# A change to a kernel

A Trainium2 kernel in raw Bass. Each change is traced through the code before it is run; then its result is given, and at the end why.

## The inputs

From the reference program:

~~~python
kernel_name = 'mk_audio_tower_d1_tok_audfeat512_r4_d1804e'
~~~

The reference program's inputs, by name, type and shape:

~~~text
x: float32 [32, 750, 128]
L0_tok_q_w: float32 [128, 128]
L0_tok_q_b: float32 [128]
L0_tok_k_w: float32 [128, 128]
L0_tok_k_b: float32 [128]
L0_tok_v_w: float32 [128, 128]
L0_tok_v_b: float32 [128]
L0_tok_o_w: float32 [128, 128]
L0_tok_o_b: float32 [128]
L0_tok_ln1_g: float32 [128]
L0_tok_ln1_b: float32 [128]
L0_tok_f1_w: float32 [128, 512]
L0_tok_f1_b: float32 [512]
L0_tok_f2_w: float32 [512, 128]
L0_tok_f2_b: float32 [128]
L0_tok_ln2_g: float32 [128]
L0_tok_ln2_b: float32 [128]
L0_tok_conv_w: float32 [128, 128, 3]
L0_tok_conv_b: float32 [128]
L0_attn_norm_w: float32 [128]
L0_attn_W_in: float32 [128, 256]
L0_attn_conv_w: float32 [128, 1, 4]
L0_attn_conv_b: float32 [128]
L0_attn_W_dt: float32 [128, 128]
L0_attn_b_dt: float32 [128]
L0_attn_W_B: float32 [128, 32]
L0_attn_W_C: float32 [128, 32]
L0_attn_W_out: float32 [128, 128]
L0_attn_log_A: float32 [128]
L0_attn_D_param: float32 [128]
L0_attn_W_ffn1: float32 [128, 256]
L0_attn_W_ffn2: float32 [256, 128]
L0_attn_W_merge: float32 [256, 128]
L0_ffn_switch_w: float32 [16, 128]
L0_ffn_switch_b: float32 [16]
L0_ffn_expert_w: float32 [16, 128, 128]
L0_ffn_expert_b: float32 [16, 128]
~~~

## The kernel

This version passes the check below. Parts that the changes do not touch are left out, as marked.

~~~python
from contextlib import ExitStack
import numpy as np
import concourse.bass as bass
from concourse import mybir
F32 = mybir.dt.float32
BF16 = mybir.dt.bfloat16
ALU = mybir.AluOpType
ACT = mybir.ActivationFunctionType
AX = mybir.AxisListType
B, L, D = 32, 750, 128
H, HD = 8, 16
LC, NL = 125, 6
# ... lines 13 to 15 left out
QC, NC = 120, 10
PQ = 2 * KTOP
F, NF = 512, 4
T, NT = 375, 3
DS = 32
E = 16
# ... lines 22 to 28 left out
ACW = F1B + NF
# ... lines 30 to 32 left out
def later(count):
    return not isinstance(count, int) or count > 0
class Steps:
    def __init__(self, clip, per_clip, before=0):
        self.base, self.n, self.per_clip = clip * per_clip, before, per_clip
    def next(self):
        self.n += 1
        return self.base + self.n
    def end(self):
        assert self.n == self.per_clip, self.n
def build(nc, x, w, out):
    ctx = ExitStack()
    with ctx:
# ... lines 46 to 53 left out
        ps = ctx.enter_context(nc.psum_tensor("ps", [128, 8, 512], F32))
# ... lines 55 to 79 left out
        ew_t = sb("ew_t", [128, E * 128])
        eb = sb("eb", [E, 128])
        sb_row = sb("sb_row", [128, E])
# ... lines 83 to 99 left out
        sw_rows = setup_sb("sw_rows", [E, 128])
        ew_raw = setup_sb("ew_raw", [128, E, 128])
# ... lines 102 to 109 left out
        with nc.Block() as block:
            @block.sync
            def _(sp):
                def load(dst, src):
                    sp.dma_start(dst, src).then_inc(s_w, 16)
# ... lines 115 to 128 left out
                load(sb_row[:, :], w["switch_b"].rearrange("(a e) -> a e", a=1).broadcast_to([128, E]))
            @block.gpsimd
            def _(pool):
                chain = [0]
                def made(ins):
                    ins.then_inc(s_const, 1)
# ... lines 135 to 151 left out
                for h in range(1, H):
# ... lines 153 to 155 left out
                    made(pool.tensor_tensor(place_of[:, :], place_of[:, :], step, ALU.add))
# ... lines 157 to 164 left out
                made(pool.tensor_scalar(pair_scale[:, :], pair_mask[:, :], HD ** -0.5, None, ALU.mult))
# ... lines 166 to 173 left out
                made(pool.iota(tiebreak[:, :], pattern=[[-1, E]], base=E, channel_multiplier=0,
# ... lines 175 to 177 left out
            def _(pe):
# ... lines 179 to 186 left out
                pe.transpose(ps[:, 0, 64:64 + E], sw_rows[:, :], ident[0:E, 0:E])
                for k in range(NF):
                    pe.transpose(ps[:, 3, 128 * k:128 * k + 128], f2w[:, k, :], ident[:, :])
                for e in range(E):
# ... lines 191 to 202 left out
            def _(dve):
# ... lines 204 to 209 left out
                dve.tensor_copy(sw_t[:, :], ps[:, 0, 64:64 + E]).then_inc(s_copied, 1)
# ... lines 211 to 225 left out
        with ExitStack() as part, nc.Block() as block:
# ... lines 227 to 239 left out
            def _(sp):
                def load(j, k):
                    if later(j - 1):
                        sp.wait_ge(s_xt, j - 1)
                    sp.dma_start(xin[:, k], x[bass.ds(j, 1)].rearrange("a (c p) d -> p (a c) d", p=LC))\
                      .then_inc(s_in[k], 16)
                def store(j, k):
                    sp.wait_ge(s_nc, j + 1)
                    sp.dma_start(norms_d[bass.ds(H * j, H), :].rearrange("h (n l) -> h n l", n=2), nrm[:, k])\
# ... lines 249 to 251 left out
                with sp.Fori(1, B // 2) as i:
# ... lines 253 to 255 left out
                for k in range(2):
                    store(B - 2 + k, k)
                for k in range(2):
                    sp.wait_ge(s_no[k], 16 * (B // 2))
            @block.tensor
            def _(pe):
                def turn_x(j, k, i):
                    pe.wait_ge(s_in[k], 16 * i + 16)
                    if later(j):
# ... lines 265 to 269 left out
                def queries(j, k):
                    pe.wait_ge(s_xc, j + 1)
                    if later(j):
# ... lines 273 to 276 left out
                def norms(j, k):
                    pe.wait_ge(s_sq, j + 1)
                    if later(j):
# ... lines 280 to 293 left out
                with pe.Fori(1, B // 2 - 1) as i:
                    pair(i)
                pair(B // 2 - 1, more=False)
            @block.scalar
            def _(act):
                def pair(i):
                    for k in range(2):
                        act.wait_ge(s_q, 2 * i + k + 1)
                        if later(2 * i + k - 1):
# ... lines 303 to 305 left out
                with act.Fori(1, B // 2) as i:
                    pair(i)
            @block.vector
            def _(dve):
                def copy_x(j, k):
                    dve.wait_ge(s_xt, j + 1)
                    if later(j - 1):
                        dve.wait_ge(s_q, j - 1)
                    dve.tensor_copy(xt[:, k], ps[:, 0:2, 0:LH]).then_inc(s_xc, 1)
                def copy_norms(j, k, i):
                    dve.wait_ge(s_n, j + 1)
                    if later(16 * i):
# ... lines 318 to 327 left out
                with dve.Fori(1, B // 2 - 1) as i:
                    pair(i)
                pair(B // 2 - 1, more=False)
        with ExitStack() as part, nc.Block() as block:
            work = part.enter_context(nc.sbuf_tensor("k_work", [128, RG, L], F32))
            mask = part.enter_context(nc.sbuf_tensor("k_mask", [128, RG, L], F32))
            count = part.enter_context(nc.sbuf_tensor("k_count", [128, RG, L], F32))
# ... lines 335 to 348 left out
            def _(sp):
                sp.dma_start(work[:, :, :], norms_d.rearrange("(g p) l -> p g l", p=128)).then_inc(s_l, 16)
                sp.wait_ge(s_p16, RG)
                sp.dma_start(place_d.rearrange("(g p) l -> p g l", p=128), place16[:, :, :]).then_inc(s_ps, 16)
                sp.wait_ge(s_ps, 16)
            @block.vector
            def _(dve):
                dve.wait_ge(s_l, 16)
                def find(i, g):
                    if later(i):
                        dve.wait_ge(s_r[g], i)
                    if not isinstance(i, int):
                        dve.sem_inc(s_seen, 1)
                    dve.max(top8[:, g, :], work[:, g, :]).then_inc(s_m[g], 1)
                def remove(i, g):
                    dve.wait_ge(s_m[g], i + 1)
                    if not isinstance(i, int):
                        dve.sem_inc(s_seen, 1)
# ... lines 367 to 389 left out
                for g in range(RG):
                    dve.wait_ge(s_k, g + 1)
                    dve.tensor_tensor_scan(count[:, g, :], mask[:, g, :], mask[:, g, :], 0.0, ALU.add, ALU.max)\
                       .then_inc(s_k, 1)
                for g in range(RG):
                    dve.wait_ge(s_k, RG + g + 1)
                    dve.tensor_tensor(place[:, g, :], count[:, g, :], mask[:, g, :], ALU.mult).then_inc(s_k, 1)
# ... lines 397 to 412 left out
def layers(nc, part, v):
    ps, ident, center, mean, vec = v["ps"], v["ident"], v["center"], v["mean"], v["vec"]
# ... lines 415 to 447 left out
    res = sb("res", [128, 2, LH])
    cen = sb("cen", [128, 2, LH])
    hid = cen
    bsq = sb("bsq", [128, 2, LH])
# ... lines 452 to 457 stand in the diff
    xn = sb("xn", [128, T])
    xp = sb("xp", [128, T + 3])
    c_ = sb("c", [128, T])
    xs_sz = sb("xs_sz", [128, 2, T])
# ... lines 462 to 470 left out
    sct = sb("sct", [LC, NT, 128])
    bt = sb("bt", [DS, T])
    ct = sb("ct", [DS, T])
    gm = sb("gm", [LC, NT, T])
    hn = sb("hn", [128, T])
    xf = sb("xf", [128, T])
    lg = sb("lg", [LC, NT, E])
    ex = sb("ex", [LC, NT, E])
    key = sb("key", [LC, NT, E])
    oh = sb("oh", [LC, NT, E])
    oh16 = sb("oh16", [LC, NT, E], BF16)
    cnt = sb("cnt", [LC, NT, E])
    m3 = sb("m3", [LC, 8, NT])
    wgt = sb("wgt", [LC, NT, E])
    wt = bt[0:E, :]
    run = sb("run", [LC, E])
    base = sct
    acc = sb("acc", [LC, NT, 128])
# ... lines 489 to 493 left out
        spread_ready spread_done ao_ready x_kept res_ready a_dve pool_seen zeroed""")
    sB = sems("""center1 cen1 squared1 var1 rstd1 hid1 f1_done ff_act ff_dve center2 cen2 squared2 var2 rstd2
        hid2 fused_ready conv_done pooled_ready h_ready b_dve b_act""")
    sC = sems("""c_center c_squared c_var c_rstd u_ready xn_ready xs_done z_proj xp_ready th_z sz_ready g_done g_ready
# ... lines 498 to 504 stand in the diff
        while q < QC * (c + 1):
            h = q // KTOP
            n = min(KTOP * (h + 1), QC * (c + 1)) - q
            runs.append((c, q - QC * c, n, h))
            q += n
    def turns(turn, eng, extra=0):
# ... lines 511 to 513 left out
        with eng.Fori(3, B - 1) as i:
            turn(i, i - 1, i - 2)
        turn(B - 1, B - 2, B - 3, more=False)
        turn(None, B - 1, B - 2)
        turn(None, None, B - 1)
    with nc.Block() as block:
        @block.sync
        def _(sp):
            def load_x(a):
                if later(a):
                    sp.wait_ge(sA["x_turned"], a)
                sp.dma_start(xin[:, :, :], x[bass.ds(a, 1)].rearrange("a (c p) d -> p (a c) d", p=LC))\
                  .then_inc(sA["x_loaded"], 16)
            def load_places(a):
                if later(a):
                    sp.wait_ge(sA["spread_done"], a)
                for c, p, n, h in runs:
                    src = place_d[bass.ds(H * a, H), :].rearrange("(a h) l -> h a l", a=2)[h:h + 1]
                    sp.dma_start(spread[p:p + n, c::NC // 2, :], src.broadcast_to([n, 2, L]))\
                      .then_inc(sA["place_loaded"], 16)
            def turn(a, b, c, more=True):
                if a is not None and more:
# ... lines 536 to 542 stand in the diff
            load_places(0)
            turns(turn, sp)
            sp.wait_ge(sC["stored"], 16 * B)
        @block.gpsimd
        def _(pool):
            for one in (blk, fused, xp, run):
                pool.memset(one[:, :], 0.0).then_inc(sA["zeroed"], 1)
            def picks(a):
                pool.wait_ge(sA["place_ready"], a + 1)
                if later(a):
                    pool.wait_ge(sA["gathered"], a)
                if not isinstance(a, int):
                    pool.sem_inc(sA["pool_seen"], 1)
# ... lines 556 to 559 left out
                    last.then_inc(sA["pick_ready"], 1)
            def keep_x(a):
                pool.wait_ge(sA["xt_ready"], a + 1)
                if later(a):
                    pool.wait_ge(sB["center1"], a)
# ... lines 565 to 575 stand in the diff
        def _(pe):
            pe.wait_ge(sA["zeroed"], 4)
            def turn_x(a):
                pe.wait_ge(sA["x_loaded"], 16 * a + 16)
                if later(a):
# ... lines 581 to 585 left out
            def keys(a):
                pe.wait_ge(sA["xt_ready"], a + 1)
                if later(a):
# ... lines 589 to 626 left out
            def turn_probs(a, c):
                pe.wait_ge(sA["prob_ready"], NC * a + c + 1)
                if c == 0:
                    pe.wait_ge(sA["mo_ready"], a + 1)
                    if later(2 * a - 2):
# ... lines 632 to 664 left out
            def center1(b):
                pe.wait_ge(sA["res_ready"], b + 1)
                if later(b):
# ... lines 668 to 687 left out
            def narrow(b, n):
# ... lines 689 to 691 left out
                for k in range(NF):
                    last = pe.matmul(ps[:, 4 + n, 0:LH], f2c[:, k, :], ff[:, k, n, :], start=False,
                                     stop=(k == NF - 1))
                if n == 1:
                    last.then_inc(sB["center2"], 1)
# ... lines 697 to 703 left out
            def product(bank, lhs, rhs, done=None, rows=128, start=True, stop=True):
                last = pe.matmul(ps[0:rows, bank, 0:T], lhs, rhs, start=start, stop=stop)
                if done:
                    last.then_inc(sC[done], 1)
# ... lines 708 to 715 stand in the diff
                    product(6, center[:, :], hn[:, :], "c_center")
            def c_variance(c, k):
                pe.wait_ge(sC["c_squared"], 3 * c + k + 1)
                product(7, mean[:, :], csq[:, :], "c_var")
# ... lines 720 to 723 left out
            def c_widen(a, c):
                if a is None:
                    pe.wait_ge(sA["ao_ready"], B)
# ... lines 727 to 731 left out
            def time_steps(c):
# ... lines 733 to 735 left out
                product(7, w_bc[:, :], xs, "bc_done", rows=2 * DS)
# ... lines 737 to 745 left out
            def turn_scaled(c):
                pe.wait_ge(sC["gm_ready"], c + 1)
                pe.wait_ge(sC["scl_ready"], c + 1)
                for k in range(NT):
                    last = pe.transpose(ps[0:LC, 6, 128 * k:128 * k + 128], dtx[:, LC * k:LC * k + LC], ident[:, :])
                last.then_inc(sC["scl_turned"], 1)
            def scan_sum(c):
                pe.wait_ge(sC["sct_ready"], c + 1)
                for k in range(NT):
                    last = pe.matmul(ps[:, 7, LC * k:T], sct[:, k, :], gm[:, k, LC * k:T], start=(k == 0),
                                     stop=(k == NT - 1), skip_group_check=True)
# ... lines 757 to 762 left out
            def logits(c):
                pe.wait_ge(sC["xf_ready"], c + 1)
                pe.wait_ge(sC["c_rstd"], 3 * c + 3)
                for k in range(NT):
                    last = pe.matmul(ps[0:LC, 7, 384 + E * k:384 + E * k + E], xf[:, LC * k:LC * k + LC], sw_t[:, :],
                                     start=True, stop=True)
                last.then_inc(sC["logit_done"], 1)
                for k in range(NT):
# ... lines 771 to 773 left out
            def counts(c):
                pe.wait_ge(sC["oh_ready"], c + 1)
                for k in range(NT + 1):
                    for m in range(min(k + 1, NT)):
                        last = pe.matmul(ps[0:LC, 7, 384 + E * k:384 + E * k + E],
                                         (causal16 if m == k else ones16)[:, :], oh16[:, m, :],
                                         start=(m == 0), stop=(m == min(k, NT - 1)))
                last.then_inc(sC["cnt_done"], 1)
            def turn_weights(c):
                pe.wait_ge(sC["wgt_ready"], c + 1)
                for k in range(NT):
                    last = pe.transpose(ps[0:E, 7, LC * k:LC * k + LC], wgt[:, k, :], ident[0:LC, 0:LC])
                last.then_inc(sC["wt_done"], 1)
            def own_rows(c):
                pe.wait_ge(sC["wt_ready"], c + 1)
                for k in range(NT):
# ... lines 790 to 792 left out
                last.then_inc(sC["base_done"], 1)
            def experts(c, k):
                for n in range(4):
                    if k == 0 and n == 0:
# ... lines 797 to 804 stand in the diff
                A, Bb, C = a is not None, b is not None, c is not None
                if C: c_center(c, 0)
                if Bb: center1(b)
                if A: keys(a)
# ... lines 809 to 812 left out
                if Bb: variance(b, 1)
# ... lines 814 to 817 left out
                if Bb: widen(b, 0)
                if A: scores(a, 1); turn_probs(a, 0)
                if Bb: widen(b, 1)
                if C: time_steps(c)
                if A: scores(a, 2); turn_probs(a, 1)
                if Bb: widen(b, 2)
# ... lines 824 to 826 left out
                if Bb: widen(b, 3)
# ... lines 828 to 831 left out
                if Bb: narrow(b, 0)
                if A: scores(a, 7); turn_probs(a, 6)
                if C: block_out(c)
                if Bb: narrow(b, 1)
# ... lines 836 to 838 left out
                if Bb: variance(b, 2)
# ... lines 840 to 842 left out
                if A: attend(a)
                if C: counts(c)
                if A: attend_out(a)
                if Bb: conv(b, 0)
# ... lines 847 to 854 stand in the diff
                if C: experts(c, 2)
            turn_x(0)
            turns(turn, pe)
        @block.scalar
        def _(act):
            act.wait_ge(sA["zeroed"], 4)
            A_SETS = "natural_log_exp_and_others", "gelu_and_others"
            def copy_x(a):
                act.wait_ge(sA["x_turned"], a + 1)
                if later(a):
                    act.wait_ge(sA["x_kept"], a)
                act.activation(xt[:, :, :], ps[:, 0:2, 0:LH], ACT.Copy).then_inc(sA["xt_ready"], 1)
# ... lines 867 to 869 left out
            def copy_queries(a):
                act.wait_ge(sA["qv_done"], a + 1)
                act.activation(qtok[:, :, :].rearrange("p (b c) d -> p b c d", b=3),
                               ps[0:LC, 0:3, :].rearrange("p b (c n) -> p b c n", c=2)[:, :, :, 0:128],
                               ACT.Copy).then_inc(sA["q_ready"], 1)
# ... lines 875 to 881 left out
            def copy_probs(a, c):
                act.wait_ge(sA["prob_turned"], NC * a + c + 1)
                act.activation(probt[:, 3:6, QC * c:QC * c + QC],
                               ps[0:LC, 3, 0:3 * QC].rearrange("p (c q) -> p c q", c=3), ACT.Copy)\
                   .then_inc(sA["probt_act"], 1)
            def z_high(a):
                act.wait_ge(sA["z_ready"], a + 1)
                act.activation(zpart[0][:, :, :], z[:, :, :], ACT.Copy).then_inc(sA["z_parts"], 1)
            def z_middle(a):
                act.wait_ge(sA["z_res"], a + 1)
                act.activation(zpart[1][:, :, :], z[:, :, :], ACT.Copy).then_inc(sA["z_parts"], 1)
            def attention_out(a):
                act.wait_ge(sA["spread_done"], a + 1)
                if later(a):
# ... lines 896 to 902 left out
            def deviation(b, k, steps):
                act.wait_ge(sB[f"var{k}"], b + 1)
                act.activation(bsq[:, :, :], ps[:, 4:6, 0:LH], ACT.Ln, bias=eps5[:, 0:1])\
                   .then_inc(sB["b_act"], 1)
                act.wait_ge(sB["b_act"], steps.next())
# ... lines 908 to 913 stand in the diff
                act.wait_ge(sB["pooled_ready"], b + 1)
                if later(b):
                    act.wait_ge(sC["hn_ready"], b)
                act.activation(hb[:, :], pooled[:, :], ACT.Relu, bias=col("conv_b")).then_inc(sB["h_ready"], 1)
# ... lines 918 to 924 left out
            def c_deviation(c, k, steps):
                act.wait_ge(sC["c_var"], 3 * c + k + 1)
                act.activation(csq[:, :], ps[:, 7, 0:T], ACT.Ln, bias=(eps6 if k == 1 else eps5)[:, 0:1])\
                   .then_inc(sC["c_act"], 1)
                act.wait_ge(sC["c_act"], steps.next())
                act.activation(csq[:, :], csq[:, :], ACT.Exp, scale=-0.5).then_inc(sC["c_rstd"], 1)
            def gates(c):
                act.wait_ge(sC["xs_done"], c + 1)
                act.activation(xp[:, 3:T + 3], ps[:, 6, 0:T], ACT.Copy).then_inc(sC["xp_ready"], 1)
# ... lines 934 to 938 left out
                act.activation(sz, ps[:, 7, 0:T], ACT.Tanh, scale=0.5).then_inc(sC["th_z"], 1)
                act.wait_ge(sC["c_ready"], c + 1)
                act.activation(xs, c_[:, :], ACT.Tanh, scale=0.5).then_inc(sC["th_c"], 1)
                act.preload_act_table_set("natural_log_exp_and_others")
            def softplus(c):
# ... lines 944 to 946 left out
                act.activation(ee_ep[:, :], ee_ep[:, :], ACT.Exp, scale=-1.0).then_inc(sC["e_ready"], 1)
                act.wait_ge(sC["bc_done"], c + 1)
                act.activation(bt[:, :], ps[0:DS, 7, 0:T], ACT.Copy).then_inc(sC["bt_ready"], 1)
                act.activation(ct[:, :], ps[DS:2 * DS, 7, 0:T], ACT.Copy).then_inc(sC["ct_ready"], 1)
# ... lines 951 to 953 left out
            def decays(c):
                act.wait_ge(sC["cum_ready"], c + 1)
                act.activation(t2_en[:, :], w1_cum[:, :], ACT.Exp, scale=-1.0).then_inc(sC["en_ready"], 1)
                act.activation(ee_ep[:, :], w1_cum[:, :], ACT.Exp).then_inc(sC["ep_ready"], 1)
            def copy_scaled(c):
                act.wait_ge(sC["scl_turned"], c + 1)
                act.activation(sct[:, :, :], ps[0:LC, 6, 0:384].rearrange("p (c d) -> p c d", c=NT), ACT.Copy)\
                   .then_inc(sC["sct_ready"], 1)
            def route_exp(c):
                act.wait_ge(sC["lg_ready"], c + 1)
                act.activation(ex[:, :, :], lg[:, :, :], ACT.Exp).then_inc(sC["ex_ready"], 1)
# ... lines 965 to 970 stand in the diff
                   .then_inc(sC["base_ready"], 1)
            def turn(a, b, c, more=True):
                A, Bb, C = a is not None, b is not None, c is not None
                act.preload_act_table_set("natural_log_exp_and_others")
                bsteps = Steps(b, 2) if Bb else None
                csteps = Steps(c, 3) if C else None
                if C: c_square(c, 0)
                if Bb: squares(b, 1)
                if A: copy_keys(a)
                if C: c_deviation(c, 0, csteps)
                if C: c_square(c, 1)
                if A: copy_queries(a)
                if C: c_deviation(c, 1, csteps)
                if Bb: deviation(b, 1, bsteps)
                if C: gates(c)
                if A: exps(a, 0)
                if Bb: rectify(b, 0)
                if A: exps(a, 1); copy_probs(a, 0)
                if Bb: rectify(b, 1)
                if C: softplus(c)
                if A: exps(a, 2); copy_probs(a, 1)
                if Bb: rectify(b, 2)
# ... lines 993 to 996 left out
                if Bb: rectify(b, 3)
# ... lines 998 to 1002 left out
                if Bb: squares(b, 2)
                if A: copy_probs(a, 7)
                if C: c_square(c, 2)
                if A: exps(a, 9); copy_probs(a, 8)
                if C: c_deviation(c, 2, csteps)
                if A: copy_probs(a, 9)
                if Bb: deviation(b, 2, bsteps)
# ... lines 1010 to 1020 stand in the diff
            copy_x(0)
            turns(turn, act)
        @block.vector
        def _(dve):
            dve.wait_ge(sA["zeroed"], 4)
            def copy_places(a):
                if later(NL * a):
                    dve.wait_ge(sA["pick_ready"], NL * a)
                dve.tensor_copy(place[:, :, :], place_t[:, :, bass.ds(H * a, H)]).then_inc(sA["place_ready"], 1)
            def take_mean(a, steps):
                dve.wait_ge(sA["xt_ready"], a + 1)
                dve.tensor_reduce(xmean[:, :], xt[:, :, :], AX.XY, ALU.add).then_inc(sA["a_dve"], 1)
                dve.wait_ge(sA["a_dve"], steps.next())
                dve.tensor_scalar(xmean[:, :], xmean[:, :], 1.0 / L, None, ALU.mult).then_inc(sA["a_dve"], 1)
# ... lines 1035 to 1042 left out
            def means(a):
                dve.wait_ge(sA["means_done"], a + 1)
                dve.tensor_scalar(mv[:, :], ps[:, 3, 1:2], col("v_b"), None, ALU.add).then_inc(sA["mv_ready"], 1)
                dve.tensor_scalar(qb[:, :], ps[:, 3, 0:1], col("q_b"), None, ALU.add).then_inc(sA["qb_ready"], 1)
                dve.wait_ge(sA["mo_done"], a + 1)
                dve.tensor_scalar(mo[:, :], ps[:, 3, 2:3], col("o_b"), None, ALU.add).then_inc(sA["mo_ready"], 1)
            def block_queries(a):
                dve.wait_ge(sA["gathered"], a + 1)
                dve.wait_ge(sA["qb_ready"], a + 1)
                for j in range(4):
                    p = slice(32 * j, 32 * j + 32)
                    last = dve.scalar_tensor_tensor(out=blk[p, PQ * j:PQ * j + PQ], in0=ps[p, 0, 0:PQ],
                                                    scalar=qb[p, 0:1], in1=pair_scale[p, :],
                                                    op0=ALU.add, op1=ALU.mult)
# ... lines 1057 to 1071 left out
            def block_rows(a, steps):
# ... lines 1073 to 1076 left out
                for j in range(4):
                    p = slice(32 * j, 32 * j + 32)
                    last = dve.tensor_tensor(ablk[p, PQ * j:PQ * j + PQ], ps[p, 0, 0:PQ], pair_mask[p, :], ALU.mult)
                last.then_inc(sA["ablk_ready"], 1)
            def z_rows(a):
                dve.wait_ge(sA["z_done"], a + 1)
                rows = ps[0:QC, 1:4, :].rearrange("p b n -> p (b n)")[:, 0:NC * 128].rearrange("p (c n) -> p c n", c=NC)
                dve.tensor_tensor(z[:, :, :], rows, rden[:, :, None].broadcast_to([QC, NC, 128]), ALU.mult)\
# ... lines 1085 to 1088 left out
            def z_low(a):
                dve.wait_ge(sA["z_parts"], 2 * a + 2)
                dve.tensor_tensor(zpart[2][:, :, :], z[:, :, :], zpart[1][:, :, :], ALU.subtract)\
                   .then_inc(sA["z_part2"], 1)
            def residual(a):
                dve.wait_ge(sA["ao_ready"], a + 1)
                dve.wait_ge(sA["x_kept"], a + 1)
                dve.tensor_tensor(res[:, :, :], res[:, :, :], ao[:, :, :], ALU.add).then_inc(sA["res_ready"], 1)
            def normed(b, k, scale, bias, steps):
                dve.wait_ge(sB[f"rstd{k}"], b + 1)
                if k == 2:
                    dve.wait_ge(sB["center2"], b + 1)
                dve.tensor_tensor(hid[:, :, :], cen[:, :, :], bsq[:, :, :], ALU.mult)\
                   .then_inc(sB["b_dve"], 1)
                dve.wait_ge(sB["b_dve"], steps.next())
                dve.tensor_scalar(hid[:, :, :], hid[:, :, :], col(scale), col(bias), ALU.mult, ALU.add)\
# ... lines 1105 to 1110 stand in the diff
                dve.wait_ge(sB["hid2"], b + 1)
                dve.tensor_tensor(fused[:, 1:L + 1].rearrange("p (n l) -> p n l", n=2), hid[:, :, :], ao[:, :, :],
                                  ALU.add).then_inc(sB["fused_ready"], 1)
            def pool_half(b, n, steps):
                dve.wait_ge(sB["conv_done"], 2 * b + n + 1)
                m = (LH + 1) // 2
                at, w = ((0, m), (m, T - m))[n]
                ins = dve.tensor_reduce(pooled[:, at:at + w],
                                        ps[:, 4 + n, 0:2 * w].rearrange("p (t two) -> p t two", two=2),
                                        AX.X, ALU.max)
                if n == 0:
                    ins.then_inc(sB["b_dve"], 1)
                    dve.wait_ge(sB["b_dve"], steps.next())
                else:
                    ins.then_inc(sB["pooled_ready"], 1)
            def c_normed(c):
                dve.wait_ge(sC["c_rstd"], 3 * c + 1)
                dve.tensor_tensor(u[:, :], ps[:, 6, 0:T], csq[:, :], ALU.mult).then_inc(sC["u_ready"], 1)
            def c_normed2(c):
                dve.wait_ge(sC["c_rstd"], 3 * c + 2)
                dve.scalar_tensor_tensor(out=xn[:, :], in0=u[:, :], scalar=col("norm_w"), in1=csq[:, :],
                                         op0=ALU.mult, op1=ALU.mult).then_inc(sC["xn_ready"], 1)
            def depthwise(c, steps):
                dve.wait_ge(sC["xp_ready"], c + 1)
                dve.tensor_scalar(c_[:, :], xp[:, 0:T], vec[:, ACW:ACW + 1], col("aconv_b"), ALU.mult, ALU.add)\
                   .then_inc(sC["c_dve"], 1)
                dve.wait_ge(sC["c_dve"], steps.next())
                for k in (1, 2, 3):
                    ins = dve.scalar_tensor_tensor(out=c_[:, :], in0=xp[:, k:k + T], scalar=vec[:, ACW + k:ACW + k + 1],
                                                   in1=c_[:, :], op0=ALU.mult, op1=ALU.add)
                    if k < 3:
                        ins.then_inc(sC["c_dve"], 1)
                        dve.wait_ge(sC["c_dve"], steps.next())
                    else:
                        ins.then_inc(sC["c_ready"], 1)
            def silus(c, steps):
                dve.wait_ge(sC["th_z"], c + 1)
                dve.tensor_scalar(sz, sz, 0.5, 0.5, ALU.mult, ALU.add).then_inc(sC["c_dve"], 1)
                dve.wait_ge(sC["c_dve"], steps.next())
                dve.tensor_tensor(sz, sz, ps[:, 7, 0:T], ALU.mult).then_inc(sC["sz_ready"], 1)
                dve.wait_ge(sC["th_c"], c + 1)
                dve.tensor_scalar(xs, xs, 0.5, 0.5, ALU.mult, ALU.add).then_inc(sC["c_dve"], 1)
                dve.wait_ge(sC["c_dve"], steps.next())
                dve.tensor_tensor(xs, xs, c_[:, :], ALU.mult).then_inc(sC["xs_ready"], 1)
            def softplus(c, steps):
                dve.wait_ge(sC["abs_ready"], c + 1)
                dve.tensor_scalar(dt[:, :], ps[:, 6, 0:T], col("b_dt"), 0.0, ALU.add, ALU.max).then_inc(sC["dt_max"], 1)
                dve.wait_ge(sC["e_ready"], c + 1)
                dve.scalar_tensor_tensor(out=t1_y[:, :], in0=ee_ep[:, :], scalar=SMALL_E, in1=ee_ep[:, :],
                                         op0=ALU.is_ge, op1=ALU.mult).then_inc(sC["c_dve"], 1)
                dve.wait_ge(sC["c_dve"], steps.next())
                dve.tensor_scalar(w1_cum[:, :], t1_y[:, :], 1.0, None, ALU.add).then_inc(sC["w1_ready"], 1)
                dve.tensor_scalar(t2_en[:, :], ee_ep[:, :], 1.0 / 3, -0.5, ALU.mult, ALU.add)\
                   .then_inc(sC["c_dve"], 1)
                dve.wait_ge(sC["c_dve"], steps.next())
                dve.tensor_tensor(t2_en[:, :], t2_en[:, :], ee_ep[:, :], ALU.mult).then_inc(sC["c_dve"], 1)
                dve.wait_ge(sC["c_dve"], steps.next())
                dve.wait_ge(sC["w1_ready"], c + 1)
                dve.scalar_tensor_tensor(out=t1_y[:, :], in0=w1_cum[:, :], scalar=-1.0, in1=ee_ep[:, :],
                                         op0=ALU.add, op1=ALU.subtract).then_inc(sC["c_dve"], 1)
                dve.wait_ge(sC["c_dve"], steps.next())
                dve.scalar_tensor_tensor(out=t1_y[:, :], in0=t2_en[:, :], scalar=1.0, in1=t1_y[:, :],
                                         op0=ALU.add, op1=ALU.mult).then_inc(sC["c_dve"], 1)
                dve.wait_ge(sC["c_dve"], steps.next())
                dve.wait_ge(sC["dt_max"], c + 1)
                dve.tensor_tensor(dt[:, :], dt[:, :], t1_y[:, :], ALU.subtract).then_inc(sC["c_dve"], 1)
                dve.wait_ge(sC["c_dve"], steps.next())
            def decays(c, steps):
                dve.wait_ge(sC["lw_ready"], c + 1)
                dve.scalar_tensor_tensor(out=lw_la[:, :], in0=w1_cum[:, :], scalar=1.0, in1=lw_la[:, :],
                                         op0=ALU.is_gt, op1=ALU.mult).then_inc(sC["c_dve"], 1)
                dve.wait_ge(sC["c_dve"], steps.next())
                dve.tensor_tensor(dt[:, :], dt[:, :], lw_la[:, :], ALU.add).then_inc(sC["c_dve"], 1)
                dve.wait_ge(sC["c_dve"], steps.next())
                dve.tensor_scalar(lw_la[:, :], dt[:, :], neg_a[:, 0:1], -20.0, ALU.mult, ALU.max)\
                   .then_inc(sC["c_dve"], 1)
                dve.wait_ge(sC["c_dve"], steps.next())
                dve.tensor_scalar(lw_la[:, :], lw_la[:, :], 20.0, None, ALU.min).then_inc(sC["c_dve"], 1)
                dve.wait_ge(sC["c_dve"], steps.next())
                dve.tensor_tensor_scan(w1_cum[:, :], ones[:, 0:1].broadcast_to([128, T]), lw_la[:, :], 0.0, ALU.mult, ALU.add)\
                   .then_inc(sC["cum_ready"], 1)
                dve.tensor_tensor(dtx[:, :], dt[:, :], xs, ALU.mult).then_inc(sC["c_dve"], 1)
                dve.wait_ge(sC["c_dve"], steps.next())
            def mask_gram(c):
                dve.wait_ge(sC["gram_done"], c + 1)
                for k, (bank, at) in enumerate(((6, 0), (7, 0), (7, T - LC))):
                    n = T - LC * k
                    last = dve.tensor_tensor(gm[:, k, LC * k:T], ps[0:LC, bank, at:at + n], causal[:, 0:n], ALU.mult)
                last.then_inc(sC["gm_ready"], 1)
            def scaled(c):
                dve.wait_ge(sC["en_ready"], c + 1)
                dve.tensor_tensor(dtx[:, :], dtx[:, :], t2_en[:, :], ALU.mult).then_inc(sC["scl_ready"], 1)
            def scan_out(c, steps):
                dve.wait_ge(sC["ep_ready"], c + 1)
                dve.wait_ge(sC["y_done"], c + 1)
                dve.tensor_tensor(t1_y[:, :], ee_ep[:, :], ps[:, 7, 0:T], ALU.mult).then_inc(sC["c_dve"], 1)
                dve.wait_ge(sC["c_dve"], steps.next())
                dve.scalar_tensor_tensor(out=t1_y[:, :], in0=xs, scalar=col("D_param"), in1=t1_y[:, :],
                                         op0=ALU.mult, op1=ALU.add).then_inc(sC["c_dve"], 1)
                dve.wait_ge(sC["c_dve"], steps.next())
                dve.tensor_tensor(t1_y[:, :], t1_y[:, :], sz, ALU.mult).then_inc(sC["y_ready"], 1)
            def block_out(c, steps):
                dve.wait_ge(sC["tail_done"], c + 1)
                dve.tensor_tensor(hn[:, :], ps[:, 6, 0:T], u[:, :], ALU.add).then_inc(sC["c_dve"], 1)
                dve.wait_ge(sC["c_dve"], steps.next())
                dve.tensor_tensor(hn[:, :], hn[:, :], hb[:, :], ALU.add).then_inc(sC["hn_ready"], 1)
            def c_normed3(c):
                dve.wait_ge(sC["c_rstd"], 3 * c + 3)
                dve.tensor_tensor(xf[:, :], ps[:, 6, 0:T], csq[:, :], ALU.mult).then_inc(sC["xf_ready"], 1)
            def by_expert(column):
                return column.broadcast_to([LC, NT, E])
            negmax, total, inv, top, p_top, pos, kept, passed = (m3[:, k, :] for k in range(8))
            def route(c, steps):
                dve.wait_ge(sC["logit_done"], c + 1)
                dve.tensor_tensor(lg[:, :, :], ps[0:LC, 7, 384:384 + NT * E].rearrange("p (c e) -> p c e", c=NT),
                                  by_expert(sb_row[0:LC, None, :]), ALU.add).then_inc(sC["c_dve"], 1)
                dve.wait_ge(sC["c_dve"], steps.next())
                dve.tensor_reduce(negmax, lg[:, :, :], AX.X, ALU.max, negate=True).then_inc(sC["c_dve"], 1)
                dve.wait_ge(sC["c_dve"], steps.next())
                dve.tensor_tensor(lg[:, :, :], lg[:, :, :], by_expert(m3[:, 0, :, None]), ALU.add)\
                   .then_inc(sC["lg_ready"], 1)
            def route2(c, steps):
                dve.wait_ge(sC["ex_ready"], c + 1)
                dve.tensor_reduce(top, ex[:, :, :], AX.X, ALU.max).then_inc(sC["c_dve"], 1)
# ... lines 1235 to 1238 left out
                dve.tensor_tensor(key[:, :, :], key[:, :, :], by_expert(tiebreak[:, None, :]), ALU.mult)\
                   .then_inc(sC["c_dve"], 1)
                dve.wait_ge(sC["c_dve"], steps.next())
                dve.tensor_reduce(pos, key[:, :, :], AX.X, ALU.max).then_inc(sC["c_dve"], 1)
# ... lines 1243 to 1247 left out
                dve.tensor_reduce(total, ex[:, :, :], AX.X, ALU.add).then_inc(sC["c_dve"], 1)
# ... lines 1249 to 1251 left out
                dve.tensor_tensor(p_top, top, inv, ALU.mult).then_inc(sC["c_dve"], 1)
                dve.wait_ge(sC["c_dve"], steps.next())
            def queue(c, steps):
                dve.wait_ge(sC["cnt_done"], c + 1)
                dve.tensor_tensor(cnt[:, :, :], ps[0:LC, 7, 384:384 + NT * E].rearrange("p (c e) -> p c e", c=NT),
                                  by_expert(run[:, None, :]), ALU.add).then_inc(sC["c_dve"], 1)
                dve.wait_ge(sC["c_dve"], steps.next())
                dve.tensor_tensor(run[:, :], run[:, :], ps[0:LC, 7, 384 + NT * E:384 + NT * E + E], ALU.add)\
                   .then_inc(sC["c_dve"], 1)
                dve.wait_ge(sC["c_dve"], steps.next())
                dve.tensor_tensor(cnt[:, :, :], cnt[:, :, :], oh[:, :, :], ALU.mult).then_inc(sC["c_dve"], 1)
                dve.wait_ge(sC["c_dve"], steps.next())
                dve.tensor_reduce(pos, cnt[:, :, :], AX.X, ALU.add).then_inc(sC["c_dve"], 1)
                dve.wait_ge(sC["c_dve"], steps.next())
                dve.tensor_scalar(kept, pos, float(CAP), None, ALU.is_le).then_inc(sC["c_dve"], 1)
                dve.wait_ge(sC["c_dve"], steps.next())
                dve.tensor_tensor(kept, kept, p_top, ALU.mult).then_inc(sC["c_dve"], 1)
                dve.wait_ge(sC["c_dve"], steps.next())
                dve.tensor_tensor(wgt[:, :, :], oh[:, :, :], by_expert(m3[:, 6, :, None]), ALU.mult)\
                   .then_inc(sC["wgt_ready"], 1)
                dve.tensor_tensor(passed, p_top, kept, ALU.subtract).then_inc(sC["c_dve"], 1)
                dve.wait_ge(sC["c_dve"], steps.next())
            def own_rows(c, steps):
                dve.wait_ge(sC["own_done"], c + 1)
                if later(16 * c):
                    dve.wait_ge(sC["stored"], 16 * c)
                for k in range(NT):
                    ins = dve.tensor_scalar(acc[:, k, :], ps[0:LC, 6, 128 * k:128 * k + 128], passed[:, k:k + 1], None,
                                            ALU.mult)
                ins.then_inc(sC["own_ready"], 1)
                dve.wait_ge(sC["own_ready"], c + 1)
                dve.wait_ge(sC["base_ready"], c + 1)
                dve.tensor_tensor(acc[:, :, :], acc[:, :, :], base[:, :, :], ALU.add)\
                   .then_inc(sC["c_dve"], 1)
# ... lines 1286 to 1316 stand in the diff
                if Bb: rectify(b, 0)
                if A: row_max(a, 1); copy_probs(a, 0)
                if Bb: rectify(b, 1)
                if C: softplus(c, csteps)
                if A: row_max(a, 2); copy_probs(a, 1)
                if Bb: rectify(b, 2)
                if C: decays(c, csteps)
# ... lines 1324 to 1327 left out
                if Bb: rectify(b, 3)
# ... lines 1329 to 1331 left out
                if C: scan_out(c, csteps)
                if A: row_max(a, 7); copy_probs(a, 6); spread_chunk(a, 7)
                if C: block_out(c, csteps)
# ... lines 1335 to 1338 left out
                if C: route(c, csteps)
                if Bb: normed(b, 2, "ln2_g", "ln2_b", bsteps); fuse(b)
                if C: route2(c, csteps)
                if A: block_rows(a, Steps(a, 3, before=2))
                if C: queue(c, csteps)
                if A: z_rows(a)
# ... lines 1345 to 1352 stand in the diff
                if A: residual(a)
                if C: experts(c, 2, csteps)
                for steps in (bsteps, csteps):
                    if steps:
                        steps.end()
            copy_places(0)
            take_mean(0, Steps(0, 3))
            turns(turn, dve)
_NAMES = {"q_w": "tok", "q_b": "tok", "k_w": "tok", "k_b": "tok", "v_w": "tok", "v_b": "tok", "o_w": "tok",
          "o_b": "tok", "ln1_g": "tok", "ln1_b": "tok", "f1_w": "tok", "f1_b": "tok", "f2_w": "tok",
# ... lines 1363 to 1370 left out
def kernel(**inputs):
# ... lines 1372 to 1381 left out
    out = nc.dram_tensor("out_0", (B, T, D), _mybir.dt.float32, kind="ExternalOutput").ap()
# ... lines 1383 to 1385 left out
~~~

## The check

Each version is built for the chip and then run in the instruction-level simulator with its race detector on. The run must end, and the outputs must be finite and agree with the reference within bounds. A version can fail by a data race, a semaphore race, a deadlock, NaN or inf, wrong values, a read of memory that it has not written, or a refusal by the build. The simulator fills memory that was never written with NaN and refuses most reads of bytes that still belong to an earlier tile.

## Change 1, to the kernel above

~~~diff
--- before.py
+++ after.py
@@ -452,6 +452,7 @@
     ff = sb("ff", [128, NF, 2, LH])
     fused = sb("fused", [128, L + 2])
     pooled = sb("pooled", [128, T])
+    part_rows = ff[0:LC, :, :, :].rearrange("p k n l -> p (k n l)")[:, 0:2048].rearrange("p (s e d) -> p s e d", s=2, e=8)
     hb = sb("hb", [128, T])
     csq = sb("csq", [128, T])
     u = sb("u", [128, T])
@@ -498,7 +499,7 @@
         c_ready th_c xs_ready dt_done abs_ready e_ready dt_max w1_ready lw_ready cum_ready en_ready ep_ready bc_done
         bt_ready ct_ready gram_done gm_ready scl_ready scl_turned sct_ready y_done y_ready tail_done hn_ready
         xf_ready logit_done lg_ready ex_ready oh_ready cnt_done wgt_ready wt_done wt_ready own_done base_done
-        base_ready own_ready exp_done bank_read acc_ready c_dve c_act stored""")
+        base_ready own_ready exp_done bank6_read bank7_read weighted summed c_pool acc_ready rows_ready c_dve c_act stored""")
     runs = []
     for c in range(NC // 2):
         q = QC * c
@@ -536,7 +537,7 @@
                     load_x(a + 1)
                     load_places(a + 1)
                 if c is not None:
-                    sp.wait_ge(sC["acc_ready"], c + 1)
+                    sp.wait_ge(sC["rows_ready"], NT * c + NT)
                     sp.dma_start(out[bass.ds(c, 1)].rearrange("a (c p) d -> p (a c) d", p=LC), acc[:, :, :])\
                       .then_inc(sC["stored"], 16)
             load_x(0)
@@ -565,11 +566,27 @@
                 if not isinstance(a, int):
                     pool.sem_inc(sA["pool_seen"], 1)
                 pool.tensor_copy(res[:, :, :], xt[:, :, :]).then_inc(sA["x_kept"], 1)
+            def sum_rows(c, k, steps):
+                rows = part_rows[:, k % 2]
+                pool.wait_ge(sC["bank7_read"], 6 * c + 2 * k + 2)
+                pool.tensor_tensor(rows[:, 0:4, :], rows[:, 0:4, :], rows[:, 4:8, :], ALU.add).then_inc(sC["c_pool"], 1)
+                pool.wait_ge(sC["c_pool"], steps.next())
+                pool.tensor_tensor(rows[:, 0:2, :], rows[:, 0:2, :], rows[:, 2:4, :], ALU.add).then_inc(sC["c_pool"], 1)
+                pool.wait_ge(sC["c_pool"], steps.next())
+                pool.tensor_tensor(rows[:, 0, :], rows[:, 0, :], rows[:, 1, :], ALU.add).then_inc(sC["summed"], 1)
+                pool.wait_ge(sC["summed"], NT * c + k + 1)
+                pool.wait_ge(sC["acc_ready"], NT * c + k + 1)
+                pool.tensor_tensor(acc[:, k, :], acc[:, k, :], rows[:, 0, :], ALU.add).then_inc(sC["rows_ready"], 1)
             def turn(a, b, c, more=True):
                 if a is not None:
                     keep_x(a)
                 if a is not None and more:
                     picks(a + 1)
+                if c is not None:
+                    steps = Steps(c, 2 * NT)
+                    for k in range(NT):
+                        sum_rows(c, k, steps)
+                    steps.end()
             picks(0)
             turns(turn, pool)
         @block.tensor
@@ -708,8 +725,9 @@
             def c_center(c, k):
                 if k == 0:
                     pe.wait_ge(sB["h_ready"], c + 1)
-                    if later(12 * c):
-                        pe.wait_ge(sC["bank_read"], 12 * c)
+                    if later(6 * c):
+                        pe.wait_ge(sC["bank6_read"], 6 * c)
+                        pe.wait_ge(sC["bank7_read"], 6 * c)
                     product(6, center[:, :], hb[:, :], "c_center")
                 else:
                     pe.wait_ge(sC["hn_ready"], c + 1)
@@ -797,8 +815,10 @@
                         pe.wait_ge(sC["own_ready"], c + 1)
                     elif k == 0 and n == 1:
                         pe.wait_ge(sC["base_ready"], c + 1)
+                    elif n % 2 == 0:
+                        pe.wait_ge(sC["bank6_read"], 6 * c + 2 * k + n // 2)
                     else:
-                        pe.wait_ge(sC["bank_read"], 12 * c + 4 * k + n - 1)
+                        pe.wait_ge(sC["bank7_read"], 6 * c + 2 * k + n // 2)
                     pe.matmul(ps[0:LC, 6 + n % 2, :], xf[:, LC * k:LC * k + LC], ew_t[:, 512 * n:512 * n + 512],
                               start=True, stop=True).then_inc(sC["exp_done"], 1)
             def turn(a, b, c, more=True):
@@ -847,8 +867,8 @@
                 if C: turn_weights(c)
                 if Bb: conv(b, 1)
                 if C: own_rows(c)
+                if C: experts(c, 0)
                 if A: spread_rows(a, 0)
-                if C: experts(c, 0)
                 if A: spread_rows(a, 1)
                 if A and more: turn_x(a + 1)
                 if C: experts(c, 1)
@@ -908,6 +928,8 @@
                 act.activation(bsq[:, :, :], bsq[:, :, :], ACT.Exp, scale=-0.5).then_inc(sB[f"rstd{k}"], 1)
             def rectify(b, k):
                 act.wait_ge(sB["f1_done"], NF * b + k + 1)
+                if k == 0 and later(NT * (b - 1)):
+                    act.wait_ge(sC["summed"], NT * (b - 1))
                 act.activation(ff[:, k, 0], ps[:, 4, 0:LH], ACT.Relu, bias=vec[:, F1B + k:F1B + k + 1])\
                    .then_inc(sB["ff_act"], 1)
             def pool_out(b):
@@ -965,6 +987,18 @@
             def copy_weights(c):
                 act.wait_ge(sC["wt_done"], c + 1)
                 act.activation(wt[:, :], ps[0:E, 7, 0:T], ACT.Copy).then_inc(sC["wt_ready"], 1)
+            def experts(b, c, k):
+                act.wait_ge(sC["wgt_ready"], c + 1)
+                act.wait_ge(sB["center2"], B if b is None else b + 1)
+                if k == 2:
+                    act.wait_ge(sC["summed"], NT * c + 1)
+                for n in range(2):
+                    act.wait_ge(sC["exp_done"], 12 * c + 4 * k + 2 * n + 2)
+                    for j in range(4):
+                        e = 8 * n + 4 + j
+                        last = act.activation(part_rows[:, k % 2, 4 * n + j, :], ps[0:LC, 7, 128 * j:128 * j + 128],
+                                              ACT.Copy, scale=wgt[:, k, e:e + 1])
+                    last.then_inc(sC["bank7_read"], 1)
             def copy_base(c):
                 act.wait_ge(sC["base_done"], c + 1)
                 act.activation(base[:, :, :], ps[0:LC, 7, 0:384].rearrange("p (c d) -> p c d", c=NT), ACT.Copy)\
@@ -1010,11 +1044,14 @@
                 if C: route_exp(c)
                 if A: z_high(a)
                 if C: copy_weights(c)
+                if A: z_middle(a)
                 if C: copy_base(c)
-                if A: z_middle(a)
                 if Bb: pool_out(b)
+                if C: experts(b, c, 0)
                 if A: attention_out(a)
                 if A and more: copy_x(a + 1)
+                if C: experts(b, c, 1)
+                if C: experts(b, c, 2)
                 for steps in (bsteps, csteps):
                     if steps:
                         steps.end()
@@ -1105,6 +1142,8 @@
                    .then_inc(sB[f"hid{k}"], 1)
             def rectify(b, k):
                 dve.wait_ge(sB["f1_done"], NF * b + k + 1)
+                if k == 0 and later(NT * (b - 1)):
+                    dve.wait_ge(sC["summed"], NT * (b - 1))
                 dve.tensor_scalar(ff[:, k, 1], ps[:, 5, 0:LH], vec[:, F1B + k:F1B + k + 1], 0.0,
                                   ALU.add, ALU.max).then_inc(sB["ff_dve"], 1)
             def fuse(b):
@@ -1286,31 +1325,30 @@
                 dve.wait_ge(sC["c_dve"], steps.next())
                 dve.wait_ge(sC["wgt_ready"], c + 1)
             def experts(c, k, steps):
-                for e in range(E):
-                    if e % 4 == 0:
-                        dve.wait_ge(sC["exp_done"], 12 * c + 4 * k + e // 4 + 1)
-                    ins = dve.scalar_tensor_tensor(out=acc[:, k, :],
-                                                   in0=ps[0:LC, 6 + e // 4 % 2, 128 * (e % 4):128 * (e % 4) + 128],
-                                                   scalar=wgt[:, k, e:e + 1], in1=acc[:, k, :],
-                                                   op0=ALU.mult, op1=ALU.add)
-                    if e % 4 < 3:
-                        ins.then_inc(sC["c_dve"], 1)
-                        dve.wait_ge(sC["c_dve"], steps.next())
-                    else:
-                        ins.then_inc(sC["bank_read"], 1)
-                        dve.wait_ge(sC["bank_read"], 12 * c + 4 * k + e // 4 + 1)
-                if k == NT - 1:
-                    dve.sem_inc(sC["acc_ready"], 1)
+                for n in range(2):
+                    dve.wait_ge(sC["exp_done"], 12 * c + 4 * k + 2 * n + 1)
+                    for j in range(4):
+                        e = 8 * n + j
+                        ins = dve.scalar_tensor_tensor(out=acc[:, k, :], in0=ps[0:LC, 6, 128 * j:128 * j + 128],
+                                                       scalar=wgt[:, k, e:e + 1], in1=acc[:, k, :],
+                                                       op0=ALU.mult, op1=ALU.add)
+                        if j < 3:
+                            ins.then_inc(sC["c_dve"], 1)
+                            dve.wait_ge(sC["c_dve"], steps.next())
+                        else:
+                            ins.then_inc(sC["bank6_read"], 1)
+                            dve.wait_ge(sC["bank6_read"], 6 * c + 2 * k + n + 1)
+                dve.sem_inc(sC["acc_ready"], 1)
             def turn(a, b, c, more=True):
                 A, Bb, C = a is not None, b is not None, c is not None
                 bsteps = Steps(b, 3) if Bb else None
-                csteps = Steps(c, 73) if C else None
+                csteps = Steps(c, 55) if C else None
                 if C: c_normed(c)
                 if A: copy_values(a); means(a)
                 if C: c_normed2(c)
                 if A: block_queries(a)
+                if Bb: normed(b, 1, "ln1_g", "ln1_b", bsteps)
                 if C: depthwise(c, csteps)
-                if Bb: normed(b, 1, "ln1_g", "ln1_b", bsteps)
                 if C: silus(c, csteps)
                 if A: row_max(a, 0)
                 if A and more: copy_places(a + 1)
@@ -1345,8 +1383,8 @@
                 if Bb: pool_half(b, 0, bsteps)
                 if A: z_rest(a)
                 if Bb: pool_half(b, 1, bsteps)
+                if A: z_low(a)
                 if C: own_rows(c, csteps)
-                if A: z_low(a)
                 if C: experts(c, 0, csteps)
                 if A and more: take_mean(a + 1, Steps(a + 1, 3))
                 if C: experts(c, 1, csteps)
~~~

### Trace

1. Hunks in diff order.
 - `part_rows`: a view of `ff[0:LC]`, 2048 of 4·2·375 = 3000 fp32 per partition, as [s=2, e=8, d=128].
 - Semaphores: `bank_read` is replaced by `bank6_read`, `bank7_read`, `weighted`, `summed`, `c_pool`; `rows_ready` is added.
 - sync: the store waits on `rows_ready` at NT·c+NT.
 - gpsimd: new `sum_rows`, touching `part_rows`, `acc`, `c_pool`, `summed`, `rows_ready`.
 - tensor: `c_center` and `experts` wait on the split bank counts, and `experts(c, 0)` goes ahead of `spread_rows(a, 0)`.
 - scalar: `rectify` waits on `summed`; new `experts` reads bank 7 and writes `part_rows`; `z_middle` goes ahead of `copy_base`.
 - vector: `rectify` waits on `summed`; `experts` keeps bank 6 only; the step total goes from 73 to 55; `normed(b, 1)` and `z_low` move earlier.

2. Step totals. Old DVE `experts` used 4 groups × 3 = 12 `c_dve` steps per k, 36 per clip. The new one uses 2 × 3 = 6, or 18. 73 − 18 = 55, as written. Pool has two `c_pool` waits per k, 6 per clip, which equals `2 * NT`. Both close.

3. Bank counts. PE for k=0 uses `own_ready` (n=0) and `base_ready` (n=1). Then n=2 waits `bank6_read` 6c+1 and n=3 waits `bank7_read` 6c+1. For k=1, n=0 waits 6c+2 and n=1 waits 6c+2. For k=2, n=3 waits 6c+5. DVE and ACT each increment their count twice per k, 6 per clip, so `c_center` at 6c means every read of the previous clip is finished. ACT waits `exp_done` 12c+4k+2n+2, the odd bank's matmul; DVE waits ...+1, the even bank's. Banks 6 and 7 have one reader each, and each matmul waits for it. These close.

4. Operands. Pool works only on SBUF (`part_rows`, `acc`). ACT reads PSUM bank 7 and takes `wgt[:, k, e:e + 1]` as a per-partition scale, which the Trainium skill's ScalarE page allows. `wgt` is ready by `act.wait_ge(sC["wgt_ready"], c + 1)`. It is overwritten for c+1 only after `cnt_done`, downstream of PE's `bank7_read` 6(c+1) wait. The view's 2·8·128 = 2048 lies inside 3000. No illegal operand appears.

5. Can the reordered queues deadlock? PE's early `experts(c, 0)` needs `own_ready`. DVE reaches `own_rows` after `z_low`, which needs ACT's `z_middle`. ACT now runs `z_middle` before `copy_base`, and `z_middle` needs `z_rest`, which DVE issues between the two pool halves; these need `conv(b, 0)` and `conv(b, 1)`, both ahead of `own_rows` on PE. ACT's `experts(b, c, 0)` precedes `attention_out`, so ACT can free bank 7 for PE before `spread_rows`. Pool's `picks(a + 1)` depends on `place_ready` and `gathered`, from earlier in the turn. No cycle is found.

6. Who owns the aliased bytes when ACT starts writing them? Readers of `ff` are the `narrow` matmuls, and the last one of n=1 increments `center2`. ACT waits `center2` at b+1, or B when b is None, before writing. In the last turn b is None and no `rectify` runs, so could k=0 overwrite slot 0 while Pool still sums the previous clip? DVE `own_rows` waits `stored` 16c, the store waits `rows_ready` 3c, PE's expert n=0 waits `own_ready`, and ACT waits `exp_done`. That chain covers every Pool operation of the previous clip. Closed for k=0, and for k=1 by program order behind it.

7. Is k=2 ordered behind Pool's reads of slot 0 for k=0? Both use `k % 2` = 0. For clip 0, Pool's order for k=0 is:
 - two folds, each with `c_pool`;
 - `rows[:, 0, :] + rows[:, 1, :]` with `.then_inc(sC["summed"], 1)`, so `summed` = 1;
 - wait `acc_ready` 1;
 - `pool.tensor_tensor(acc[:, k, :], acc[:, k, :], rows[:, 0, :], ALU.add).then_inc(sC["rows_ready"], 1)`.

 The last instruction still reads `rows[:, 0, :]`, elements 0..127 of the view, after `summed` has reached 1. ACT's k=2 waits `summed` NT·0+1 = 1, then its n=0, j=0 activation writes `part_rows[:, 0, 0, :]`: the same 128 elements on the same 125 partitions.

8. Does another chain order that read before that write? ACT also waits `exp_done` 10. PE's k=2 n=0 waits `bank6_read` 4 and n=1 waits `bank7_read` 4. The first shows that DVE finished k=1, hence that `acc_ready` was raised for k=0; the second is ACT's own count. Neither shows that Pool's last add ran. Only `rows_ready` ≥ 1, or a later Pool count such as `summed` ≥ 2, would show it, and ACT waits on neither. The only printed wait on `rows_ready` is sync's, for the whole clip, which cannot come before k=2. `x_kept` for the next clip also comes later on Pool's queue, and ACT does not wait for it here. The read and the write are unordered.

9. The same gap at `rectify`. In turn (3, 2, 1), b=2, ACT waits `summed` NT·1 = 3 and writes `ff[:, 0, 0]`, elements 0..374. Pool's final add for clip 0, k=2, reads elements 0..127 of slot 0 after raising `summed` to 3. ACT's earlier work that turn depends on PE, DVE and on picks that Pool issued before `sum_rows(0, ...)`. `own_rows`, with its `stored` wait, comes later in the turn. So this pair is unordered too. DVE's `ff[:, 0, 1]`, elements 375..749, is read only by the folds, which `summed` does cover.

10. Remaining places. The `acc` handover DVE → Pool holds: DVE waits `bank6_read` before `sem_inc(acc_ready)`, and Pool waits for it. The store needs all three `rows_ready` of the clip. `normed(b, 1)` ahead of `depthwise` needs `rstd1`, which ACT issues ahead of `gates`. The unused `weighted` is harmless.

11. Weighing. Counts, bank handovers and queue order hold. The fault is that `summed` is raised one instruction before Pool's last read of the row. Timing usually leaves room, since PE waits for DVE's k=1 pass, so values might well come out right; no semaphore makes that certain. The missing edge exists on every schedule and is met first in clip 0: Pool's add for k=0 against ACT's k=2 write of `part_rows[:, 0, 0, :]`. The `rectify` pair follows in the next turn. The forecast is a data race in SBUF.

Verdict before the run: it fails with a data race (chance of passing: 8 in 100).

### Result

The version failed with a data race.

~~~text
RaceCondition: Single-core race (core 0)
WRITE(ff) without proper synchronization with prior op READ(ff) which is Pool instruction #259, but this WRITE is only synchronized with Pool instructions through #258.
Prior Instruction I-974 :  PL TensorTensor wait:S[acc_ready]>=1 out=[dt.float32@acc_set:[[384, 125], [1, 128]]] in=[dt.float32@acc_set:[[384, 125], [1, 128]], dt.float32@ff_set:[[3000, 125], [1, 128]]] op=AluOpType.add  update:S[rows_ready]++1
Current Instruction I-3722 : ACT Activation wait:S[exp_done]>=10 out=[dt.float32@ff_set:[[3000, 125], [1, 128]]] in=[dt.float32@ps_set+3584:[[4096, 125], [1, 128]], 0, dt.float32@wgt_set+36:[[48, 125], [1, 1]], 0] func=ActivationFunctionType.Copy 
~~~

## Trying a fix

Step 7 found it: Pool #259 (I-974) is the add that reads `rows[:, 0, :]` and raises `rows_ready`; #258 raised `summed`, which the ACT write I-3722 waits on. Step 9's `rectify` pair has the same slip. Both need `rows_ready`, the count of the last read.

~~~diff
--- before.py
+++ after.py
@@ -930,5 +930,5 @@
                 act.wait_ge(sB["f1_done"], NF * b + k + 1)
                 if k == 0 and later(NT * (b - 1)):
-                    act.wait_ge(sC["summed"], NT * (b - 1))
+                    act.wait_ge(sC["rows_ready"], NT * (b - 1))
                 act.activation(ff[:, k, 0], ps[:, 4, 0:LH], ACT.Relu, bias=vec[:, F1B + k:F1B + k + 1])\
                    .then_inc(sB["ff_act"], 1)
@@ -992,5 +992,5 @@
                 act.wait_ge(sB["center2"], B if b is None else b + 1)
                 if k == 2:
-                    act.wait_ge(sC["summed"], NT * c + 1)
+                    act.wait_ge(sC["rows_ready"], NT * c + 1)
                 for n in range(2):
                     act.wait_ge(sC["exp_done"], 12 * c + 4 * k + 2 * n + 2)
@@ -1144,5 +1144,5 @@
                 dve.wait_ge(sB["f1_done"], NF * b + k + 1)
                 if k == 0 and later(NT * (b - 1)):
-                    dve.wait_ge(sC["summed"], NT * (b - 1))
+                    dve.wait_ge(sC["rows_ready"], NT * (b - 1))
                 dve.tensor_scalar(ff[:, k, 1], ps[:, 5, 0:LH], vec[:, F1B + k:F1B + k + 1], 0.0,
                                   ALU.add, ALU.max).then_inc(sB["ff_dve"], 1)
~~~

`rows_ready` also rises once per k, so the thresholds stay right. Pool's add for k=0 needs only the k=0 work of ACT and DVE, so the k=2 wait closes no cycle. Pool's wait on its own `summed` orders the next `rows_ready` increment after the counted one. The main risk is a second fault that the race hid, in the middle loop or in Pool's new chain; the printed orders show none. Chance of passing: 77 in 100.

The patched version passed the check.

The patched version passed, so the three waits together close the reported race in the simulator; it was not run on a chip. The patch cures the fault and keeps the split between ACT, DVE and Pool. No hunk was tested alone. The one at DVE's `rectify` adds more order than needed: `ff[:, 0, 1]` is elements 375..749, and the last add reads 0..127. The try's sentence that Pool's add for k=0 needs only the k=0 work of ACT and DVE leaves out Pool's own queue: `keep_x(a)` and `picks(a + 1)` come before `sum_rows`, and part of the body of `picks` is left out. That the new waits close no cycle therefore rests on the passed run, for the simulator.

## Why change 1 failed

The rule, from the message and the code: the write must be ordered after the last read, by a wait on the reader's own increment or through a later one that implies it. Here the last read is in the add that raises `rows_ready`, and the awaited `summed` comes one instruction before it.

The original kernel accumulated in DVE and had no `part_rows`, so no row sums of Pool lay in `ff`. A chip is exposed too: the Trainium skill's architecture page calls unsynchronised concurrent access a real hazard.

The trace in hindsight. The forecast was right. Step 7 decided it and step 8 excluded other chains. Step 9's second pair, ACT's `rectify`, is likely real, though the message does not name it; the patched version waits there on `rows_ready`, but that hunk was not run alone. Step 5's deadlock check leaned on `z_rest`, whose body is left out; the patched version's pass settles that doubt for the simulator. Step 11's "Timing usually leaves room" is a guess, not run.

To carry over. When a buffer slot is reused by another engine, check that the writer is ordered after the last instruction that reads the slot, directly or through a chain of waits. A count raised by an earlier step does not show that this instruction has finished; its own count, or a later one that implies it, does.
